# A change to a kernel

A Trainium2 kernel in raw Bass. Each change is traced through the code before it is run; then its result is given, and at the end why.

## The kernel

This version passes the check below. Parts that the changes do not touch are left out, as marked.

~~~python
from contextlib import ExitStack
import numpy as np
import concourse.bass as bass
from concourse import mybir
F32 = mybir.dt.float32
BF16 = mybir.dt.bfloat16
U32 = mybir.dt.uint32
ALU = mybir.AluOpType
ACT = mybir.ActivationFunctionType
AX = mybir.AxisListType
P = 128
B, S, D = 2, 1024, 128
# ... lines 13 to 18 left out
HID = 512
HC = HID // P
NH0, DH0, WIN = 4, 32, 64
KW = P + WIN
PADC = P * (T0 + 1)
E, TOPK, I = 8, 2, 352
NH1, DH1 = 16, 8
DC = 64
NB = 512
EPS = 1e-5
PACK_A = [("woT", D), ("wqT", D), ("wkT", D), ("wvT", D), ("ident", P), ("headmask", NH0), ("b1row", HID),
          ("b2row", D), ("alpha", 1), ("theta", 1), ("b1col", HC), ("b2col", 1), ("ones", 1), ("masks", 3 * KW), ("ones3", P),
          ("w1T", HID), ("w2", HID), ("w2T", HID)]
# ... lines 32 to 45 left out
        self.sem, self.n = sem, 0
# ... lines 47 to 58 left out
        def sem(name):
            return ctx.enter_context(nc.semaphore(name))
# ... lines 61 to 63 left out
        def w(name):
            for off, t in held:
                if name in off:
                    a, n = off[name]
                    return t[:, a:a + n]
# ... lines 69 to 74 left out
        ps = ctx.enter_context(nc.psum_tensor("ps", [P, 8, NB], F32))
# ... lines 76 to 117 left out
def residual_norm(nc, sems, ident, ps, X, Y, mv, XNT, epsc, number, out=None):
    NJ = TT // 4
    with ExitStack() as c:
# ... lines 121 to 130 left out
        four = [slice(4 * j, 4 * j + 4) for j in range(NJ)]
        @block.vector
        def _(dve):
            own = RowStatistics(stats2, mv2, sems["x_summed"], sems["x_stats"], TT * number)
            def factors(j, src, std, rstd, shift, deviation, ready):
# ... lines 136 to 138 left out
                dve.scalar_tensor_tensor(out=shift[:, four[j], :], in0=src[:, four[j], 0:1], scalar=-1.0, in1=rstd[:, four[j], :],
                                         op0=ALU.mult, op1=ALU.mult).then_inc(sems[ready], 1)
            def factors_y(j):
                factors(j, mv, std, rstd, shift, "std_ready", "factors")
            def sum_x(j):
                for t in range(4 * j, 4 * j + 4):
                    dve.scalar_tensor_tensor(out=XP[:, t, :], in0=Y[:, t, :], scalar=rstd[:, t, :], in1=X[:, t, :],
                                             op0=ALU.mult, op1=ALU.add).then_inc(sems["xp_ready"], 1)
# ... lines 147 to 160 left out
            if out is None:
                factors_x(NJ - 1)
                at_least(dve, "factors2", 2 * NJ)
                for t in range(4 * (NJ - 1), TT):
                    dve.tensor_scalar(XN[:, t, :], XP[:, t, :], rstd2[:, t, :], shift2[:, t, :], ALU.mult,
                                      ALU.add).then_inc(sems["xn_last"], 1)
        @block.scalar
        def _(act):
            def scaled(dst, src, scale, bias, ready):
                for t in range(4 * j, 4 * j + 4):
                    act.activation(dst[:, t, :], src[:, t, :], ACT.Identity, bias=bias[:, t, :], scale=scale[:, t, :]).then_inc(sems[ready], 1)
# ... lines 172 to 211 left out
                    ins = pe.transpose(ps[:, t // 4, P * (t % 4):P * (t % 4 + 1)], XN[:, t, :], ident)
                    if t % 4 == 3:
                        ins.then_inc(sems["turned"], 1)
        @block.sync
        def _(sp):
            if out is not None:
                rows = out.rearrange("(t p) d -> p t d", p=P)
                for j in range(NJ):
                    at_least(sp, "x_ready", j + 1)
                    sp.dma_start(rows[:, four[j], :], X[:, four[j], :]).then_inc(sems["stored"], 16)
                at_least(sp, "stored", 16 * NJ)
def first_layer(nc, sem, w, ident, idb, ps, X, Y, y_stat, epsc, WA, WB, packA, packB, x_in, mem,
                loaded_a, loaded_b, loaded_x):
    SCALE = 1.0 / float(np.sqrt(DH0).astype(np.float32))
    with ExitStack() as c0:
        def sb(name, shape, dt=F32):
            return c0.enter_context(nc.sbuf_tensor(name, shape, dt))
        XT = sb("XT", [P, PADC])
        OT = sb("OT", [P, ROWS])
        dzsum = sb("dzsum", [P, HID])
        errsum = sb("errsum", [P, D])
        G1, G2 = ps[:, 6, :], ps[:, 7, :]
        with ExitStack() as c:
            def sbi(name, shape, dt=F32):
                return c.enter_context(nc.sbuf_tensor(name, shape, dt))
            XR = sbi("XR", [P, T0, D])
            XN = sbi("XN", [P, T0, D])
            KM = sbi("KM", [P, NH0, PADC])
            QT = sbi("QT", [P, PADC])
            V = sbi("V", [P, T0 + 1, D])
            masks = sbi("masks", [P, 3, 2, KW], BF16)
            ones_b = sbi("ones_b", [P, P], BF16)
            stats, mv = sbi("stats", [P, T0, 6]), sbi("mv", [P, T0, 2])
            std, rstd = sbi("std", [P, T0, 1]), sbi("rstd", [P, T0, 1])
            b1s = sbi("b1s", [P, HID], BF16)
            b1t = sbi("b1t", [P, 2, HID])
            b1h = sbi("b1h", [P, 2, HID], BF16)
            nwoT = sbi("nwoT", [P, D])
            mem_in, dve_done, var_ready, std_ready = (sem("mem_in"), sem("l0_dve_done"), sem("l0_var_ready"),
# ... lines 251 to 258 stand in the diff
            with nc.Block() as block:
                @block.sync
                def _(sp):
                    sp.dma_start(XR[NPM:P, 0, :], x_in[0:NPM, :]).then_inc(loaded_x, 16)
                    sp.dma_start(XR[:, 1:8, :], x_in[NPM:NPM + 7 * P, :].rearrange("(t p) d -> p t d", p=P)).then_inc(loaded_x, 16)
                    sp.dma_start(XR[0:NPM, 8, :], x_in[S - NPM:S, :]).then_inc(loaded_x, 16)
                    sp.dma_start(XR[:, 9:T0, :], x_in[S:TOK, :].rearrange("(t p) d -> p t d", p=P)).then_inc(loaded_x, 16)
                    for t, a, b in OWN:
                        sp.dma_start(XR[a:b, t, :], mem).then_inc(loaded_x, 16)
                        sp.dma_start(XN[a:b, t, :], mem).then_inc(mem_in, 16)
                    sp.dma_start(X[:, :, :], x_in.rearrange("(t p) d -> p t d", p=P)).then_inc(x_in_ready, 16)
                    sp.dma_start(WB[:, :], packB).then_inc(loaded_b, 16)
                @block.gpsimd
                def _(pool):
                    pool.memset(epsc[:, :], EPS).then_inc(pool_init, 1)
                    pool.memset(XT[:, 0:NPM], 0.0).then_inc(x_padded, 1)
                    pool.memset(XT[:, PADC - NPM:PADC], 0.0).then_inc(x_padded, 1)
                    pool.memset(b1s[:, :], 0.0).then_inc(pool_init, 1)
                    pool.memset(dzsum[:, :], 0.0).then_inc(pool_init, 1)
                    pool.memset(errsum[:, :], 0.0).then_inc(pool_init, 1)
                    pool.wait_ge(loaded_a, 16)
                    pool.tensor_copy(idb[:, :], ident).then_inc(cast, 1)
                    pool.tensor_copy(ones_b[:, :], w("ones3")).then_inc(cast, 1)
                    for n in range(2):
                        pool.tensor_copy(masks[:, :, n, :], w("masks").rearrange("p (m k) -> p m k", m=3)).then_inc(cast, 1)
                    pool.wait_ge(cast, 4)
                @block.vector
                def _(dve):
                    chain = Count(dve_done)
                    dve.wait_ge(loaded_x, 16 * 6)
                    dve.wait_ge(dve_done, norm_statistics(dve, chain, XR, T0, stats, mv))
                    dve.nop().then_inc(var_ready, 1)
                    dve.wait_ge(std_ready, 1)
                    dve.wait_ge(dve_done, chain.add(dve.reciprocal(rstd[:, :, :], std[:, :, :])))
                    for t in range(T0):
                        a, b = {0: (NPM, P), 8: (0, NPM)}.get(t, (0, P))
# ... lines 295 to 307 stand in the diff
                    chain.add(dve.tensor_copy(b1s[0:1, :], b1h[0:1, 0, :]))
                    dve.wait_ge(dve_done, chain.add(dve.tensor_tensor(b1t[:, 0, :], b1, b1h[:, 0, :], ALU.subtract)))
                    dve.wait_ge(dve_done, chain.add(dve.tensor_copy(b1h[:, 1, :], b1t[:, 0, :])))
                    chain.add(dve.tensor_copy(b1s[32:33, :], b1h[32:33, 1, :]))
# ... lines 312 to 317 stand in the diff
                    act.wait_ge(pool_init, 1)
                    act.wait_ge(var_ready, 1)
                    act.activation(std[:, :, :], mv[:, :, 1:2], ACT.Sqrt, bias=epsc[:, :]).then_inc(std_ready, 1)
                    for j in range(5):
                        act.wait_ge(turned, j + 1)
                        n = NB if j < 4 else P
                        act.activation(XT[:, NPM + NB * j:NPM + NB * j + n], ps[:, j % 2, 0:n], ACT.Copy).then_inc(xt_ready, 1)
                    act.wait_ge(loaded_a, 16)
                    for j in range(5):
                        n = NB if j < 4 else PADC - 4 * NB
# ... lines 328 to 345 stand in the diff
                    pe.wait_ge(mem_in, 32)
                    for t in range(T0):
                        pe.wait_ge(xn_ready, t + 1)
                        if t % 4 == 0 and t >= 8:
                            pe.wait_ge(xt_ready, t // 4 - 1)
                        ins = pe.transpose(ps[:, (t // 4) % 2, P * (t % 4):P * (t % 4 + 1)], XN[:, t, :], ident)
                        if t % 4 == 3 or t == T0 - 1:
                            ins.then_inc(turned, 1)
                    pe.wait_ge(x_padded, 2)
                    for j in range(5):
                        n = NB if j < 4 else PADC - 4 * NB
# ... lines 357 to 369 stand in the diff
                            ins.then_inc(v_ready, 1)
            Pm = sbi("Pm", [P, NH0, KW])
            PTA, PTB = sbi("PTA", [P, NH0, P]), sbi("PTB", [WIN, NH0, P])
            nmax, rowsum, rinv = sbi("nmax", [P, 2, NH0]), sbi("rowsum", [P, NH0]), sbi("rinv", [P, NH0])
            nbias = sbi("nbias", [P, NH0])
            rwide = sbi("rwide", [P, NH0, DH0])
            Osb = sbi("Osb", [P, P])
            Th, H2, U, W2 = sbi("Th", [P, HID]), sbi("H2", [P, HID]), sbi("U", [P, HID]), sbi("W2", [P, HID])
            dz = sbi("dz", [P, HID])
            hT, err, errT = sbi("hT", [P, HC, P]), sbi("err", [P, D]), sbi("errT", [P, P])
            names = ("s_ready nmax_ready nbias_ready p_ready rwide_ready pt_ready pta_out ptb_out o_ready osb_ready ot_ready "
                     "z_ready th_ready h_ready ht_ready ht_out err_psum err_ready errt_psum errt_ready dh_ready "
                     "dz_ready g1_done g2_done sums_done u_done w_done sum_e").split()
            q = {n: sem("l0_" + n) for n in names}
            SB = (0, 1)
            OB, ZB, HB, EB = 2, 3, 4, 5
            with nc.Block() as block:
                @block.tensor
                def _(pe):
                    pe.wait_ge(cast, 4)
                    for s in range(T0 + 2):
                        t, g, l = s, s - 1, s - 2
                        if t < T0:
                            m = 1 if t == 0 else 2 if t == 8 else 0
                            if t:
                                pe.wait_ge(q["pta_out"], t)
                                pe.wait_ge(q["ptb_out"], t)
                            for k in range(2):
                                dst = ps[:, SB[k], 0:2 * KW]
                                pe.matmul(dst, QT[:, NPM + P * t:NPM + P * (t + 1)],
                                          KM[:, 2 * k:2 * k + 2, P * t:P * t + KW], start=True, stop=False)
                                ins = pe.matmul(dst, idb[:, :], masks[:, m, :, :], start=False, stop=True)
                            ins.then_inc(q["s_ready"], 1)
                        if 0 <= g < T0:
                            if g:
                                pe.wait_ge(q["dz_ready"], g)
                            xt = XT[:, NPM + P * g:NPM + P * (g + 1)]
                            pe.matmul(ps[:, ZB, :], xt, w("w1T"), start=True, stop=False)
                            pe.matmul(ps[:, ZB, :], ones_b[:, :], b1s[:, :], start=False, stop=True).then_inc(q["z_ready"], 1)
                        if 0 <= l < T0:
                            pe.wait_ge(q["dz_ready"], l + 1)
                            pe.matmul(G1, XN[:, l, :], dz[:, :], start=(l == 0), stop=(l == T0 - 1)).then_inc(q["g1_done"], 1)
                        if 0 <= g < T0:
                            pe.wait_ge(q["h_ready"], g + 1)
                            if g:
                                pe.wait_ge(q["ht_out"], g)
                            for k in range(HC):
# ... lines 417 to 424 stand in the diff
                        if 0 <= g < T0:
                            pe.wait_ge(q["ht_out"], g + 1)
                            pe.wait_ge(q["ot_ready"], g + 1)
                            if g:
                                pe.wait_ge(q["errt_ready"], g)
                            for k in range(HC):
                                pe.matmul(ps[:, EB, 0:D], hT[:, k, :], w("w2T")[:, P * k:P * (k + 1)], start=(k == 0), stop=False)
                            pe.matmul(ps[:, EB, 0:D], OT[:, P * g:P * (g + 1)], nwoT[:, :], start=False, stop=True).then_inc(q["err_psum"], 1)
                        if t < T0:
                            pe.wait_ge(q["rwide_ready"], t + 1)
                            if t:
                                pe.wait_ge(q["ot_ready"], t)
                            pe.matmul(ps[:, OB, P:2 * P], rwide[:, :, :].rearrange("p h d -> p (h d)"), ident,
                                      start=True, stop=True)
                            pe.wait_ge(q["pta_out"], t + 1)
                            pe.wait_ge(q["ptb_out"], t + 1)
                            for h in range(NH0):
                                hs = slice(DH0 * h, DH0 * (h + 1))
                                pe.matmul(ps[hs, OB, 0:P], V[:, t, hs], PTA[:, h, :], start=True, stop=False)
                            for h in range(NH0):
                                hs = slice(DH0 * h, DH0 * (h + 1))
                                ins = pe.matmul(ps[hs, OB, 0:P], V[0:WIN, t + 1, hs], PTB[:, h, :], start=False, stop=True,
                                                tile_position=(0, DH0 * h))
                            ins.then_inc(q["o_ready"], 1)
                        if 0 <= g < T0:
                            pe.wait_ge(q["err_ready"], g + 1)
                            pe.transpose(ps[:, EB, P:2 * P], err[:, :], ident).then_inc(q["errt_psum"], 1)
                            pe.matmul(G2, err[:, :], H2[:, :], start=(g == 0), stop=(g == T0 - 1)).then_inc(q["g2_done"], 1)
                            pe.wait_ge(q["errt_ready"], g + 1)
                            pe.wait_ge(q["h_ready"], g + 1)
                            pe.matmul(ps[:, ZB, :], errT[:, :], w("w2"), start=True, stop=True).then_inc(q["dh_ready"], 1)
                @block.scalar
                def _(act):
                    for s in range(T0 + 1):
                        t, g = s, s - 1
                        if 0 <= g < T0:
                            act.wait_ge(q["z_ready"], g + 1)
                            if g:
                                act.wait_ge(q["w_done"], g)
                            act.activation(Th[:, :], ps[:, ZB, :], ACT.Tanh, scale=0.5).then_inc(q["th_ready"], 1)
                        if t < T0:
                            act.wait_ge(q["nbias_ready"], t + 1)
                            if t:
                                act.wait_ge(q["pt_ready"], NH0 * t)
                                act.wait_ge(q["rwide_ready"], t)
                            for h in range(NH0):
                                act.activation(Pm[:, h, :], ps[:, SB[h // 2], KW * (h % 2):KW * (h % 2 + 1)], ACT.Exp,
                                               bias=nbias[:, h:h + 1], scale=SCALE,
                                               accum_out=rowsum[:, h:h + 1]).then_inc(q["p_ready"], 1)
                        if 0 <= g < T0:
                            act.wait_ge(q["ht_ready"], g + 1)
                            if g:
                                act.wait_ge(q["err_psum"], g)
                            act.activation(hT[:, :, :], ps[:, HB, :].rearrange("p (k n) -> p k n", k=HC), ACT.Copy,
                                           scale=0.5).then_inc(q["ht_out"], 1)
                        if t < T0:
                            act.wait_ge(q["pt_ready"], NH0 * (t + 1))
                            if t:
                                act.wait_ge(q["o_ready"], t)
                            act.activation(PTB[:, :, :], ps[0:WIN, SB[1], :].rearrange("p (k n) -> p k n", k=NH0),
                                           ACT.Copy).then_inc(q["ptb_out"], 1)
                        if 0 <= g < T0:
                            act.wait_ge(q["errt_psum"], g + 1)
                            if g:
                                act.wait_ge(q["dh_ready"], g)
                            act.activation(errT[:, :], ps[:, EB, P:2 * P], ACT.Copy).then_inc(q["errt_ready"], 1)
                        if t < T0:
                            act.wait_ge(q["o_ready"], t + 1)
                            if t:
                                act.wait_ge(q["ot_ready"], t)
                            act.activation(Osb[:, :], ps[:, OB, 0:P], ACT.Copy).then_inc(q["osb_ready"], 1)
                @block.vector
                def _(dve):
                    dve.wait_ge(x_in_ready, 16)
                    for s in range(T0 + 1):
                        t, g = s, s - 1
                        if t < T0:
                            dve.wait_ge(q["s_ready"], t + 1)
                            if t:
                                dve.wait_ge(q["nbias_ready"], t)
                                dve.wait_ge(q["p_ready"], NH0 * t)
                            for k in range(2):
                                dve.tensor_reduce(nmax[:, t % 2, 2 * k:2 * k + 2], ps[:, SB[k], 0:2 * KW].rearrange("p (h k) -> p h k", h=2),
                                                  AX.X, ALU.max, negate=True).then_inc(q["nmax_ready"], 1)
                            dve.wait_ge(q["nmax_ready"], 2 * (t + 1))
                            dve.tensor_scalar(nbias[:, :], nmax[:, t % 2, :], SCALE, None, ALU.mult).then_inc(q["nbias_ready"], 1)
                        if 0 <= g < T0:
                            dve.wait_ge(q["th_ready"], g + 1)
                            if g:
                                dve.wait_ge(q["g2_done"], g)
                                dve.wait_ge(q["ht_ready"], g)
                            dve.scalar_tensor_tensor(out=H2[:, :], in0=Th[:, :], scalar=1.0, in1=ps[:, ZB, :],
                                                     op0=ALU.add, op1=ALU.mult).then_inc(q["h_ready"], 1)
                            dve.wait_ge(q["h_ready"], g + 1)
                            dve.scalar_tensor_tensor(out=U[:, :], in0=Th[:, :], scalar=1.0, in1=H2[:, :],
                                                     op0=ALU.subtract, op1=ALU.mult).then_inc(q["u_done"], 1)
                        if t < T0:
                            dve.wait_ge(q["p_ready"], NH0 * (t + 1))
                            dve.reciprocal(rinv[:, :], rowsum[:, :]).then_inc(q["sum_e"], 1)
                            dve.wait_ge(q["sum_e"], t + 1)
                            if t:
                                dve.wait_ge(q["o_ready"], t)
                            dve.tensor_copy(rwide[:, :, :], rinv[:, :].unsqueeze(2).to_broadcast([P, NH0, DH0])).then_inc(q["rwide_ready"], 1)
                            dve.wait_ge(q["pt_ready"], NH0 * (t + 1))
                            dve.tensor_copy(PTA[:, :, :], ps[:, SB[0], :].rearrange("p (k n) -> p k n", k=NH0)).then_inc(q["pta_out"], 1)
                        if 0 <= g < T0:
                            dve.wait_ge(q["err_psum"], g + 1)
                            if g:
                                dve.wait_ge(q["g2_done"], g)
                                dve.wait_ge(q["sums_done"], 2 * g)
                            dve.tensor_tensor(err[:, :], ps[:, EB, 0:D], w("b2row"), ALU.add).then_inc(q["err_ready"], 1)
                            dve.wait_ge(q["u_done"], g + 1)
                            if g:
                                dve.wait_ge(q["dz_ready"], g)
                            dve.scalar_tensor_tensor(out=W2[:, :], in0=Th[:, :], scalar=2.0, in1=U[:, :],
                                                     op0=ALU.mult, op1=ALU.subtract).then_inc(q["w_done"], 1)
                        if t < T0:
                            dve.wait_ge(q["osb_ready"], t + 1)
                            dve.tensor_tensor(OT[:, P * t:P * (t + 1)], Osb[:, :], ps[:, OB, P:2 * P], ALU.mult).then_inc(q["ot_ready"], 1)
                        if 0 <= g < T0:
                            dve.wait_ge(q["dh_ready"], g + 1)
                            dve.wait_ge(q["w_done"], g + 1)
                            if g:
                                dve.wait_ge(q["g1_done"], g)
                                dve.wait_ge(q["sums_done"], 2 * g)
                            dve.scalar_tensor_tensor(out=dz[:, :], in0=W2[:, :], scalar=2.0, in1=ps[:, ZB, :],
                                                     op0=ALU.add, op1=ALU.mult).then_inc(q["dz_ready"], 1)
                @block.gpsimd
                def _(pool):
                    for g in range(T0):
                        if g:
                            pool.wait_ge(q["sums_done"], 2 * g)
                        pool.wait_ge(q["err_ready"], g + 1)
                        pool.tensor_tensor(errsum[:, :], errsum[:, :], err[:, :], ALU.add).then_inc(q["sums_done"], 1)
                        pool.wait_ge(q["dz_ready"], g + 1)
                        pool.tensor_tensor(dzsum[:, :], dzsum[:, :], dz[:, :], ALU.add).then_inc(q["sums_done"], 1)
        updated_mlp(nc, sem, w, ident, ps, XT, OT, dzsum, errsum, G1, G2, Y, y_stat, loaded_b)
def updated_mlp(nc, sem, w, ident, ps, XT, OT, dzsum, errsum, G1, G2, Y, y_stat, loaded_b):
    with ExitStack() as c:
# ... lines 564 to 566 left out
        w1n, w2n = sb("w1n", [P, HID]), sb("w2n", [P, HID])
        w1k, w2k = sb("w1k", [P, HID]), sb("w2k", [P, HID])
        g2s = sb("g2s", [P, HID])
# ... lines 570 to 576 left out
        z_ready, h_ready, swa_psum, swa_ready, mem_psum, mem_ready = (sem("um_z_ready"), sem("um_h_ready"), sem("um_swa_psum"),
# ... lines 578 to 583 left out
        with nc.Block() as block:
            @block.vector
            def _(dve):
                chain = Count(dve_done)
                chain.add(dve.tensor_scalar(keep[:, :], w("alpha"), -1.0, 1.0, ALU.mult, ALU.add))
                for n in range(3):
                    chain.add(dve.tensor_scalar(nth[:, n:n + 1], w("theta"), -0.5 ** n, None, ALU.mult))
                dve.tensor_copy(g2s[:, :], G2).then_inc(g2s_ready, 1)
                dve.wait_ge(dve_done, chain.n)
                chain.add(dve.tensor_scalar(w1k[:, :], w("w1T"), keep[:, :], None, ALU.mult))
                chain.add(dve.tensor_scalar(w2k[:, :], w("w2T"), keep[:, :], None, ALU.mult))
                chain.add(dve.tensor_scalar(b1k[:, :], w("b1col"), keep[:, :], None, ALU.mult))
                chain.add(dve.tensor_scalar(b2k[:, :], w("b2col"), keep[:, :], None, ALU.mult))
                dve.wait_ge(dve_done, chain.n)
                dve.scalar_tensor_tensor(out=w1n[:, :], in0=G1, scalar=nth[:, 2:3], in1=w1k[:, :],
                                         op0=ALU.mult, op1=ALU.add).then_inc(new_ready, 1)
                dve.wait_ge(bsum_ready, 1)
                dve.scalar_tensor_tensor(out=b1n[:, :], in0=ps[:, 0, 0:HC], scalar=nth[:, 2:3], in1=b1k[:, :],
                                         op0=ALU.mult, op1=ALU.add).then_inc(new_ready, 1)
                dve.scalar_tensor_tensor(out=b2n[:, :], in0=ps[:, 0, HC:HC + 1], scalar=nth[:, 0:1], in1=b2k[:, :],
                                         op0=ALU.mult, op1=ALU.add).then_inc(new_ready, 1)
                dve.wait_ge(g2t_ready, 1)
                dve.scalar_tensor_tensor(out=w2n[:, :], in0=ps[:, 1, :], scalar=nth[:, 1:2], in1=w2k[:, :],
                                         op0=ALU.mult, op1=ALU.add).then_inc(new_ready, 1)
                for j in range(NJ):
# ... lines 609 to 615 left out
                    dve.scalar_tensor_tensor(out=a1[:, :], in0=t1[:, :], scalar=1.0, in1=swaT[:, :],
                                             op0=ALU.add, op1=ALU.mult).then_inc(a_done, 1)
                    dve.wait_ge(tanh_ready, 2 * j + 2)
                    dve.wait_ge(mem_ready, j + 1)
                    dve.scalar_tensor_tensor(out=a2[:, :], in0=t2[:, :], scalar=1.0, in1=memT[:, :],
                                             op0=ALU.add, op1=ALU.mult).then_inc(a_done, 1)
# ... lines 622 to 632 left out
            def _(pe):
# ... lines 634 to 641 left out
                def z_of(j):
                    for k in range(HC):
                        if j:
                            pe.wait_ge(h_ready, HC * (j - 1) + k + 1)
                        pe.matmul(ps[:, k, :], w1n[:, P * k:P * (k + 1)], XT[:, NPM + cols[j]:NPM + cols[j] + NB],
                                  start=True, stop=True).then_inc(z_ready, 1)
# ... lines 648 to 654 left out
                for j in range(NJ):
                    if j:
                        pe.wait_ge(mem_ready, j)
                    for k in range(HC):
                        pe.wait_ge(h_ready, HC * j + k + 1)
# ... lines 660 to 679 left out
            def _(act):
                def y_of(j):
                    act.wait_ge(turned, j + 1)
                    act.activation(Y[:, 4 * j:4 * j + 4, :], ps[:, 6, :].rearrange("p (t d) -> p t d", d=D), ACT.Copy,
                                   scale=0.5).then_inc(y_ready, 1)
                act.wait_ge(new_ready, 4)
                for j in range(NJ):
                    for k in range(HC):
                        act.wait_ge(z_ready, HC * j + k + 1)
                        if j and k == 0:
                            act.wait_ge(mem_psum, j)
                        act.activation(hT[:, k, :], ps[:, k, :], ACT.Silu, bias=b1n[:, k:k + 1]).then_inc(h_ready, 1)
# ... lines 692 to 699 left out
                    act.activation(t1[:, :], ps[:, 6, :], ACT.Tanh, scale=0.5).then_inc(tanh_ready, 1)
                    act.wait_ge(g_psum, 2 * j + 2)
                    act.activation(t2[:, :], ps[:, 7, :], ACT.Tanh, scale=0.5).then_inc(tanh_ready, 1)
# ... lines 703 to 708 left out
def experts(nc, sem, w, ident, ps, XNT, Y, y_stat, loaded_b, WC, packC, loaded_c):
    with ExitStack() as c:
# ... lines 711 to 717 left out
        with nc.Block() as block:
# ... lines 719 to 732 left out
            def _(dve):
# ... lines 734 to 748 left out
                then(dve.tensor_tensor(w2[:, :, :], ee[:, :, :], w1[:, :, :], ALU.mult))
                then(dve.tensor_copy(IF[:, :, :], I8[:, :, 0:2]))
                no = w("expert_no").unsqueeze(1).to_broadcast([P, TT, E])
                for k, (cc, CC, ww) in enumerate(((c1, C1, w1), (c2, C2, w2))):
                    then(dve.tensor_tensor(cc[:, :, :], IF[:, :, k:k + 1].to_broadcast([P, TT, E]), no, ALU.is_equal))
                    then(dve.tensor_tensor(CC[:, :, :], cc[:, :, :], ww[:, :, :].to_broadcast([P, TT, E]), ALU.mult))
# ... lines 755 to 761 left out
        ct_psum, ct_out, comb_out, cb_ready, gu_ready, silu_ready, cw_ready, mixed, h_ready, down_done, yt_out, turned, y_out = (
            sem("ex_" + n) for n in ("ct_psum ct_out comb_out cb_ready gu_ready silu_ready cw_ready mixed h_ready down_done yt_out "
                                     "turned y_out").split())
# ... lines 765 to 779 left out
        with nc.Block() as block:
            @block.tensor
            def _(pe):
                pe.transpose(ps[:, TB, 0:P], COMB[:, :, :].rearrange("p t e -> p (t e)"), ident).then_inc(ct_psum, 1)
                def gate_up(i, ch):
# ... lines 785 to 787 left out
                    wait(pe, h_ready, u_reader(i, ch))
                    pe.matmul(ps[:, GB + ch % 2, :], wg[:, P * ch:P * (ch + 1)], x, start=True, stop=True)
                    pe.matmul(ps[:, UB + ch % 4, :], wu[:, P * ch:P * (ch + 1)], x, start=True, stop=True).then_inc(gu_ready, 1)
                def down(i, ch):
                    wait(pe, h_ready, NC * i + ch + 1)
# ... lines 793 to 821 left out
            def _(act):
# ... lines 823 to 832 left out
                def body(i, first):
                    for ch in range(NC):
                        n = NC * i + ch
                        wait(act, gu_ready, n + 1)
                        wait(act, h_ready, n - 1)
# ... lines 838 to 848 left out
            def _(pool):
                def body(i):
                    for ch in range(NC):
# ... lines 852 to 855 left out
                        wait(pool, h_ready, n - 1)
                        pool.tensor_tensor(cw[:, ch % 2, :], sg[:, ch % 2, :], CB[:, e, :], ALU.mult).then_inc(cw_ready, 1)
# ... lines 858 to 861 left out
            def _(dve):
                def body(i, first, last):
                    for ch in range(NC):
# ... lines 865 to 867 left out
                        if rest:
# ... lines 869 to 871 left out
                            dve.tensor_tensor(cw[a:b, ch % 2, :], sg[a:b, ch % 2, :], CB[a:b, e, :], ALU.mult).then_inc(mixed, 1)
# ... lines 873 to 875 left out
                        dve.tensor_tensor(h[:, ch % 2, :], cw[:, ch % 2, :], ps[:, UB + ch % 4, :], ALU.mult).then_inc(h_ready, 1)
# ... lines 877 to 890 left out
            def _(sp):
# ... lines 892 to 895 left out
                def body(i):
                    for e in range(E):
                        wait(sp, cb_ready, 16 * (E * i + e))
                        wait(sp, h_ready, NC * (i - 1) + last_chunk(e) + 1)
# ... lines 900 to 904 left out
def second_attention(nc, sem, w, ident, idb, ps, XNT, Y, y_stat, loaded_c):
    NG = B * NH1 // 4
    KC = S // P
    SCALE = 1.0 / float(np.sqrt(np.float32(NH1 + DC + DC)))
# ... lines 909 to 911 left out
    with ExitStack() as c0:
# ... lines 913 to 925 left out
        def stack_rows(pool, n):
            for k, (dst, a, b, value) in enumerate(((QS, 64, MR, 0.0), (KS, 64, MR, 0.0), (KS, MR, KR, 1.0))):
                pool.wait_ge(rows_set, 1 + 3 * n + k)
                pool.memset(dst[a:b, n, :, :], value).then_inc(rows_set, 1)
        def stack(sp, g):
# ... lines 931 to 933 left out
            for i in range(3):
                rows = slice(3 * DH1 * i, 3 * DH1 * (i + 1))
# ... lines 936 to 938 left out
        with ExitStack() as c:
# ... lines 940 to 945 left out
            ct_psum, ct_ready, q_psum, k_psum, v_psum, q_read, k_read, v_read, dve_done = (
                sem("sp_" + n) for n in "ct_psum ct_ready q_psum k_psum v_psum q_read k_read v_read dve_done".split())
            qk_ready, first_part, rest_ready, second_part, split = (
                sem("sp_" + n) for n in "qk_ready first_part rest_ready second_part split".split())
            NJ = TOK // NB
            with nc.Block() as block:
# ... lines 952 to 984 left out
                def _(act):
# ... lines 986 to 990 left out
                    for j in range(NJ):
                        if j + 1 < NJ:
                            compressed(j + 1)
                        for k in range(2):
                            u = 2 * j + k
                            act.wait_ge(qk_ready, u + 1)
# ... lines 997 to 1001 left out
                def _(dve):
                    chain = Count(dve_done)
                    def third_part(u):
                        dve.wait_ge(second_part, u + 1)
                        dve.tensor_tensor(SPL[:, (u // 2) % 2, u % 2, 2, :], rest[:, u % 2, :], SPL[:, (u // 2) % 2, u % 2, 1, :],
                                          ALU.subtract).then_inc(split, 1)
                    dve.wait_ge(rows_set, 1)
                    for j in range(NJ):
                        pos = slice(NB * (j % 2), NB * (j % 2 + 1))
                        cos, sin = w("cos")[:, pos], w("sin")[:, pos]
                        for k, (bank, psum, read, bs) in enumerate((((1, 2, 3), q_psum, q_read, ("b_uq", "b_qr", "b_qr_sw")),
# ... lines 1013 to 1015 left out
                            wait(dve, qk_ready, u)
                            chain.add(dve.scalar_tensor_tensor(out=r1[:, :], in0=ps[:, bank[1], :], scalar=w(bs[1]), in1=cos,
                                                               op0=ALU.add, op1=ALU.mult))
                            n = chain.add(dve.scalar_tensor_tensor(out=r2[:, :], in0=ps[:, bank[2], :], scalar=w(bs[2]), in1=sin,
                                                                   op0=ALU.add, op1=ALU.mult))
# ... lines 1021 to 1025 left out
                            dve.tensor_tensor(qk[:, u % 2, :], r3[:, :], r2[:, :], ALU.add).then_inc(qk_ready, 1)
# ... lines 1027 to 1029 left out
                            wait(dve, split, u - 1)
# ... lines 1031 to 1041 left out
                    dve.wait_ge(split, 2 * NJ)
                    dve.wait_ge(v_read, NJ)
                @block.sync
                def _(sp):
                    for j in range(NJ):
                        b, pos = j // 2, slice(NB * (j % 2), NB * (j % 2 + 1))
                        for k, parts in enumerate((parts_q, parts_k)):
                            sp.wait_ge(split, 2 * j + k + 1)
# ... lines 1050 to 1061 left out
        (st_used, pv_done, s_ready, smax_done, ms_ready, vg_ready, ou_ready, turned, small_done,
         rd_ready) = (sem("sm_" + n) for n in
                              "st_used pv_done s_ready smax_done ms_ready vg_ready ou_ready turned small_done rd_ready".split())
# ... lines 1065 to 1076 left out
        def item_count(g, k, half=1):
            return 2 * (IT * g + 3 + k) + half + 1
        def slot_count(g, s, half=1, last=False):
            return item_count(g, items(last).index(("scores", s // 4, s % 4)), half)
# ... lines 1081 to 1096 left out
        with nc.Block() as block:
# ... lines 1098 to 1120 left out
            def _(pe):
# ... lines 1122 to 1164 left out
                def body(g, first, last):
                    s = 0
                    for k, (kind, kc, h) in enumerate(items(last)):
# ... lines 1168 to 1195 left out
            def _(act):
# ... lines 1197 to 1204 left out
                def body(g, first, last):
                    s = 0
                    for k, (kind, kc, h) in enumerate(items(last)):
# ... lines 1208 to 1211 left out
                        for n in range(2):
                            act.wait_ge(st_ready, at + n)
                            wait(act, pv_done, SLOTS * g + 4 * (kc - 2) + 2 * (n + 1))
                            act.activation(PR[:, kc % 2, h, NB * n:NB * (n + 1)], ps[:, ST + n, :], ACT.Exp,
                                           scale=SCALE).then_inc(st_used, 1)
# ... lines 1217 to 1228 left out
            def _(dve):
# ... lines 1230 to 1250 left out
                def divide(g, n):
# ... lines 1252 to 1256 left out
                    dve.tensor_tensor(ATT[:, bass.ds(g // 4, 1), 4 * n:4 * n + 4, bass.ds(g % 4, 1), :].rearrange("p o q r (h d) -> p (o q r) h d", h=4),
                                      sums[:, :, :, 0:DH1], rd.to_broadcast([P, 4, 4, DH1]), ALU.mult).then_inc(rd_ready, 1)
# ... lines 1259 to 1308 left out
def channel_mix(nc, sem, w, ident, ps, XNT, Y, y_stat):
    NJ = TOK // NB
    with ExitStack() as c:
# ... lines 1312 to 1318 left out
        rk_ready, r_out, k_out, ka_ready, v_ready, o_ready, turned, y_ready = (
            sem("cm_" + n) for n in "rk_ready r_out k_out ka_ready v_ready o_ready turned y_ready".split())
        with nc.Block() as block:
            @block.vector
            def _(dve):
                dve.tensor_scalar(om[:, 0:1], w("mu_r"), -1.0, 1.0, ALU.mult, ALU.add).then_inc(one_minus, 1)
                dve.tensor_scalar(om[:, 1:2], w("mu_k"), -1.0, 1.0, ALU.mult, ALU.add).then_inc(one_minus, 1)
                dve.wait_ge(one_minus, 2)
                dve.wait_ge(zero, 4)
                for b in range(B):
                    for n, dst in enumerate((pr, pk)):
                        dve.tensor_scalar(dst[:, S * b + 1:S * (b + 1)], XNT[:, S * b:S * (b + 1) - 1], om[:, n:n + 1], None,
                                          ALU.mult).then_inc(shifted, 1)
                for b in range(B):
                    for h in range(2):
                        a = S * b + NB * h
                        dve.wait_ge(shifted, 2 * (b + 1))
                        for mu, p, x in (("mu_r", pr, xr), ("mu_k", pk, xk)):
                            dve.scalar_tensor_tensor(out=x[:, a:a + NB], in0=XNT[:, a:a + NB], scalar=w(mu), in1=p[:, a:a + NB],
                                                     op0=ALU.mult, op1=ALU.add).then_inc(mixed, 1)
                for j in range(NJ):
                    dve.wait_ge(k_out, j + 1)
                    wait(dve, v_ready, j - 1)
                    dve.tensor_tensor(ka[:, j % 2, :], kr[:, j % 2, :], kr[:, j % 2, :], ALU.mult).then_inc(ka_ready, 1)
                    dve.wait_ge(v_ready, j + 1)
                    dve.wait_ge(r_out, j + 1)
                    wait(dve, turned, j - 1)
                    dve.tensor_tensor(o[:, j % 2, :], r[:, j % 2, :], ps[:, 4 + j % 2, :], ALU.mult).then_inc(o_ready, 1)
# ... lines 1347 to 1358 left out
            def _(pe):
                def rk(j):
                    pe.wait_ge(mixed, 2 * (j + 1))
                    wait(pe, r_out, j - 1)
                    wait(pe, k_out, j - 1)
# ... lines 1364 to 1366 left out
                for j in range(NJ):
# ... lines 1368 to 1371 left out
                    pe.matmul(ps[:, 4 + j % 2, :], w("W_vT"), ka[:, j % 2, :], start=True, stop=True).then_inc(v_ready, 1)
# ... lines 1373 to 1378 left out
            def _(act):
                for j in range(NJ):
                    act.wait_ge(rk_ready, j + 1)
                    wait(act, ka_ready, j - 1)
                    act.activation(kr[:, j % 2, :], ps[:, 2 + j % 2, :], ACT.Relu).then_inc(k_out, 1)
# ... lines 1384 to 1397 left out
def _layout(x):
# ... lines 1399 to 1408 left out
    b1row = np.zeros((P, HID), np.float32)
    b1row[[0, 32, 64]] = g["L0_attn_b1"]
    masks, ones3 = _constants()
    a = {
# ... lines 1413 to 1415 left out
        "headmask": (np.arange(P)[:, None] // DH0 == np.arange(NH0)).astype(np.float32),
        "b1row": b1row, "b2row": rows(g["L0_attn_b2"]), "alpha": rows(g["L0_attn_alpha"]), "theta": rows(g["L0_attn_theta"]),
        "b1col": g["L0_attn_b1"].reshape(HC, P).T, "b2col": col(g["L0_attn_b2"]), "ones": np.ones((P, 1), np.float32),
        "w1T": g["L0_attn_w1"].T, "w2": g["L0_attn_w2"],
        "w2T": g["L0_attn_w2"].T.reshape(HC, P, D).transpose(1, 0, 2).reshape(P, HID),
# ... lines 1421 to 1467 left out
~~~

## The check

Each version is built for the chip and then run in the instruction-level simulator with its race detector on. The run must end, and the outputs must be finite and agree with the reference within bounds. A version can fail by a data race, a semaphore race, a deadlock, NaN or inf, wrong values, a read of memory that it has not written, or a refusal by the build. The simulator fills memory that was never written with NaN and refuses most reads of bytes that still belong to an earlier tile. The race detector takes semaphore waits and drains, with what follows from them, as order. Queue order serves between TensorE's matmuls and transposes, except in the row-tile case below; on another engine it does not order a compute instruction's write after an earlier compute instruction's read, whatever the distance. It also counts as data races, when nothing orders them, two engines on one PSUM bank and 32-partition quadrant, reads included; two matmuls from different row tiles of one tiling mode into one bank and quadrant; and two Pool instructions in which different Q7 cores both read or both write the same 16 partitions, the cores being counted from each operand's start partition. A wait on an engine's compute instruction covers its earlier compute instructions. Most reads of SBUF or PSUM bytes last written under another tensor's name are refused, padding included.

## Change 1, to the kernel above

~~~diff
--- before.py
+++ after.py
@@ -251,8 +251,8 @@
                                                       sem("l0_std_ready"))
             x_padded = sem("x_padded")
             xn_ready, turned, xt_ready = sem("l0_xn_ready"), sem("l0_turned"), sem("l0_xt_ready")
-            qk_ready, q_out, k_out, v_ready, v_out = (sem("qk_ready"), sem("q_out"), sem("k_out"), sem("v_ready"),
-                                                      sem("v_out"))
+            qk_ready, q_out, k_out, k_out_dve, v_ready, v_out, v_out_dve = (
+                sem(n) for n in "qk_ready q_out k_out k_out_dve v_ready v_out v_out_dve".split())
             x_in_ready, cast = sem("x_in_ready"), sem("l0_cast")
             pool_init = sem("pool_init")
             OWN = [(0, 0, NPM), (8, NPM, P)]
@@ -295,13 +295,6 @@
                         dve.tensor_scalar(XN[a:b, t, :], XR[a:b, t, :], mv[a:b, t, 0:1], rstd[a:b, t, :],
                                           ALU.subtract, ALU.mult).then_inc(xn_ready, 1)
                     dve.wait_ge(loaded_a, 16)
-                    for j in range(5):
-                        dve.wait_ge(qk_ready, 2 * j + 2)
-                        n = NB if j < 4 else PADC - 4 * NB
-                        dve.wait_ge(k_out, 4 * j + 2)
-                        for h in (2, 3):
-                            dve.tensor_scalar(KM[:, h, NB * j:NB * j + n], ps[:, 4 + j % 2, 0:n],
-                                              w("headmask")[:, h:h + 1], None, ALU.mult).then_inc(k_out, 1)
                     dve.wait_ge(pool_init, 2)
                     b1 = w("b1row")
                     dve.wait_ge(dve_done, chain.add(dve.tensor_copy(b1h[:, 0, :], b1)))
@@ -312,6 +305,17 @@
                     dve.wait_ge(dve_done, chain.add(dve.tensor_tensor(b1t[:, 1, :], b1t[:, 0, :], b1h[:, 1, :], ALU.subtract)))
                     dve.wait_ge(dve_done, chain.add(dve.tensor_copy(b1s[64:65, :], b1t[64:65, 1, :])))
                     dve.wait_ge(dve_done, chain.add(dve.tensor_scalar(nwoT[:, :], w("woT"), -1.0, None, ALU.mult)))
+                    for j in range(5):
+                        dve.wait_ge(qk_ready, 2 * j + 2)
+                        n = NB if j < 4 else PADC - 4 * NB
+                        dve.wait_ge(k_out, 2 * (j + 1))
+                        for h in (2, 3):
+                            dve.tensor_scalar(KM[:, h, NB * j:NB * j + n], ps[:, 4 + j % 2, 0:n],
+                                              w("headmask")[:, h:h + 1], None, ALU.mult).then_inc(k_out_dve, 1)
+                    for j in (1, 3):
+                        dve.wait_ge(v_ready, j + 1)
+                        dve.tensor_copy(V[:, 4 * j:4 * j + 4, :], ps[:, 6 + j % 2, :].rearrange("p (t d) -> p t d", d=P)).then_inc(v_out_dve, 1)
+                    dve.wait_ge(v_out_dve, 2)
                 @block.scalar
                 def _(act):
                     act.dma_start(WA[:, :], packA).then_inc(loaded_a, 16)
@@ -328,18 +332,16 @@
                         act.wait_ge(qk_ready, 2 * j + 1)
                         act.activation(QT[:, NB * j:NB * j + n], ps[:, 2 + j % 2, 0:n], ACT.Copy).then_inc(q_out, 1)
                         act.wait_ge(qk_ready, 2 * j + 2)
-                        if j:
-                            act.wait_ge(k_out, 4 * j)
                         for h in (0, 1):
                             act.activation(KM[:, h, NB * j:NB * j + n], ps[:, 4 + j % 2, 0:n], ACT.Copy,
                                            scale=w("headmask")[:, h:h + 1]).then_inc(k_out, 1)
-                    for j in range(5):
+                    for j in (0, 2, 4):
                         act.wait_ge(v_ready, j + 1)
                         m = min(4, T0 + 1 - 4 * j)
                         act.activation(V[:, 4 * j:4 * j + m, :],
                                        ps[:, 6 + j % 2, 0:m * P].rearrange("p (t d) -> p t d", d=P),
                                        ACT.Copy).then_inc(v_out, 1)
-                    act.wait_ge(v_out, 5)
+                    act.wait_ge(v_out, 3)
                 @block.tensor
                 def _(pe):
                     pe.wait_ge(loaded_a, 16)
@@ -357,13 +359,14 @@
                         pe.wait_ge(xt_ready, min(j + 1, 5))
                         if j >= 2:
                             pe.wait_ge(q_out, j - 1)
-                            pe.wait_ge(k_out, 4 * (j - 1))
+                            pe.wait_ge(k_out, 2 * (j - 1))
+                            pe.wait_ge(k_out_dve, 2 * (j - 1))
                         pe.matmul(ps[:, 2 + j % 2, 0:n], w("wqT"), XT[:, NB * j:NB * j + n], start=True, stop=True).then_inc(qk_ready, 1)
                         pe.matmul(ps[:, 4 + j % 2, 0:n], w("wkT"), XT[:, NB * j:NB * j + n], start=True, stop=True).then_inc(qk_ready, 1)
                     for t in range(T0 + 1):
                         j = t // 4
                         if t % 4 == 0 and j >= 2:
-                            pe.wait_ge(v_out, j - 1)
+                            pe.wait_ge(v_out if j % 2 == 0 else v_out_dve, j // 2)
                         ins = pe.matmul(ps[:, 6 + j % 2, P * (t % 4):P * (t % 4 + 1)], XT[:, P * t:P * (t + 1)], w("wvT"),
                                         start=True, stop=True)
                         if t % 4 == 3 or t == T0:
@@ -417,8 +420,8 @@
                                 ins = pe.transpose(ps[:, HB, P * k:P * (k + 1)], H2[:, P * k:P * (k + 1)], ident)
                             ins.then_inc(q["ht_ready"], 1)
                         if t < T0:
-                            pe.wait_ge(q["p_ready"], NH0 * (t + 1))
                             for h in range(NH0):
+                                pe.wait_ge(q["p_ready"], NH0 * t + max(h + 1, 2))
                                 pe.transpose(ps[:, SB[0], P * h:P * (h + 1)], Pm[:, h, 0:P], ident)
                             for h in range(NH0):
                                 pe.transpose(ps[0:WIN, SB[1], P * h:P * (h + 1)], Pm[:, h, P:KW], ident).then_inc(q["pt_ready"], 1)
~~~

### Trace

1. Hunks in the diff's order.
   - Semaphores: the tuple gains `k_out_dve` and `v_out_dve`.
   - DVE: the loop over `KM[:, 2:4]` (banks 4 and 5) leaves its place before `pool_init`.
   - DVE: that loop returns after the `nwoT` write, waits `k_out >= 2*(j+1)` and increments `k_out_dve`. New copies fill V for j = 1, 3 from bank 7 on `v_out_dve`, with a last wait for 2.
   - ACT: the wait `k_out, 4*j` goes, the V loop keeps j = 0, 2, 4, and the last wait becomes 3.
   - PE: the wait before projection j is split into `k_out` and `k_out_dve`, both at 2*(j-1). The V wait picks a semaphore by parity at j // 2.
   - PE, second block: the transposes of Pm into bank 0 wait `NH0*t + max(h+1, 2)`, each head in turn.

2. Names and sizes. Seven targets stand left of the unpacking and the string holds seven words in the same order. T0 is left out, but `XR[:, 9:T0, :]` takes the S rows from S to TOK = B*S, which is 8 tiles, so T0 = 17. PADC = 128*18 = 2304, and piece j = 4 has 2304 - 2048 = 256 columns. NPM = 64 follows from `XR[NPM:P, 0, :]` being filled with `x_in[0:NPM, :]`. Two more semaphores add to a list whose full length is not printed, and no printed line gives a total.

3. PE against the readers of banks 4 and 5. PE writes `ps[:, 4 + j % 2, 0:n]` freely at j = 0 and 1.
   - At j = 2 it waits `k_out >= 2` and `k_out_dve >= 2`. ACT has then read piece 0 twice and DVE twice.
   - At j = 3 the values are 4 and 4, so piece 1 is read out of bank 5.
   - At j = 4 they are 6 and 6, so piece 2 is out of bank 4.
   
   Each semaphore has one incrementing engine, so no count can be made up of the other engine's progress. The Q banks keep `q_out, j - 1`.

4. Can ACT and DVE read one K bank together now that ACT lost `act.wait_ge(k_out, 4 * j)`? Piece 0: ACT reads bank 4 for heads 0 and 1, giving k_out = 2. DVE passes `k_out >= 2` and reads bank 4. ACT goes on to piece 1, in bank 5. ACT returns to bank 4 only for piece 2, behind `qk_ready >= 6`. That sixth increment is on the K matmul of j = 2, which PE issues after `k_out_dve >= 2`, so DVE has left piece 0. For piece 3, `qk_ready >= 8` stands behind `k_out_dve >= 4`; for piece 4, `qk_ready >= 10` stands behind 6. In the other direction, DVE enters piece j after ACT has finished it, by `k_out >= 2*(j+1)`. The removed wait is replaced through PE on every trip that returns to a bank.

5. Contents of KM. ACT writes heads 0 and 1, DVE heads 2 and 3, over columns 512j to 512j + n, with the last piece ending at 2304. The byte ranges are disjoint. DVE reads headmask after `dve.wait_ge(loaded_a, 16)`, which stays ahead of the moved loop.

6. The moved DVE work. The b1 splitting waits `pool_init >= 2`; Pool increments that on epsc and then on b1s, both before its own wait on loaded_a. This needs nothing from PE or ACT. Values of `dve_done` are unchanged, since neither the KM instructions nor the V copies belong to the chain. The b1h, b1t and nwoT lines keep their waits, and the KM loop shares no bytes with them.

7. V evacuation. The 18 tiles give v_ready increments at t = 3, 7, 11, 15, 17, five in all. PE's waits are:
   - j = 2: `v_out >= 1`, ACT's copy of group 0 out of bank 6.
   - j = 3: `v_out_dve >= 1`, DVE's copy of group 1 out of bank 7.
   - j = 4: `v_out >= 2`, ACT's copy of group 2 out of bank 6.
   
   ACT touches only bank 6 and DVE only bank 7, each after `v_ready >= j + 1`, so PE has by then finished group j, and in this block it returns to that bank only behind these waits.

8. Operands of the new copy. `ps[:, 7, :]` is 512 fp32, viewed as [128, 4, 128]. V[:, 4:8, :] and V[:, 12:16, :] have the same shape. VectorE may read PSUM and write SBUF. ACT fills tiles 0-3, 8-11 and 16-17 with m = 4, 4, 2, so all 18 tiles are written once.

9. Is there a cycle? PE projection 4 needs DVE's K piece 2, which needs ACT's piece 2 and qk_ready 6, already issued. DVE finishes piece 4 after ACT's piece 4 and only then waits for V group 1. PE at V group 3 waits for that copy, which depends on v_ready 2, raised earlier. ACT's group 4 waits v_ready 5, behind PE's v_out 2 and behind group 3. The chain always points backwards.

10. End of the block. ACT waits `v_out >= 3`, which is its exact total and covers its earlier KM and QT writes. DVE waits `v_out_dve >= 2`, also its exact total, covering KM. The next block's reads of KM and V then rely on the block boundary, as do those of QT and nwoT.

11. Second block, bank 0. Exp for heads 0 and 1 reads `SB[0]`, for heads 2 and 3 `SB[1]`, from `ps[:, SB[h // 2], ...]`. With t = 0 the transposes wait 2, 2, 3, 4; with t = 5 they wait 22, 22, 23, 24; with t = 16, 66, 66, 67, 68. Could transpose 0 overwrite scores still needed in bank 0? At 4t + 2 both ACT reads of bank 0 are complete, and the maximum without the `max` would have been 1, which would collide with head 1's read. DVE's `tensor_reduce` on both banks ended before `nbias_ready`, hence before any p_ready of this t. Of the two score banks, ACT meanwhile reads bank 1 only.

12. Bank 1 in the same step. Its transposes follow the h = 3 wait of 4t + 4 in PE's program, so all Exp reads of bank 1 are finished. Pm head h is written before its own transpose by `h + 1`; ACT writing head 2 touches other bytes than the reads of heads 0 and 1.

13. Reuse of Pm. ACT at t + 1 waits `pt_ready >= 4(t+1)`. Those increments sit on the bank 1 transposes, which come after the bank 0 ones on PE; the Trainium skill's TensorE page says matmuls complete in program order, so the unsignalled reads of Pm are covered. DVE's PTA copy uses the same count before it reads bank 0.

14. Weighing. No race, cycle, unwritten byte or wrong count appears. The riskiest new accesses are ACT's reads of a K bank without its own wait on DVE, closed by `pe.wait_ge(k_out_dve, 2 * (j - 1))` ahead of qk_ready, and the early bank 0 transposes, closed by `max(h + 1, 2)`. The version is expected to pass, with the unseen semaphore total as a small remaining doubt.

Verdict before the run: it passes the check (chance of passing: 95 in 100).

### Result

The version passed the check.

## Why change 1 passed

A near version failed with a data race:

~~~text
PsumBankConflict: PSUM bank conflict (core 0): DVE READ(ps) and the earlier Activation READ(ps) both use PSUM bank 4, partitions 0-31, and nothing orders them: the earlier instruction is Activation instruction #10 and engine DVE is only synchronized with Activation instructions through #5.
Prior Instruction I-209 : ACT Activation out=[dt.float32@KM_set+2304:[[9216, 128], [1, 512]]] in=[dt.float32@ps_set+2048:[[4096, 128], [1, 512]], 0, dt.float32@WA_set+641:[[3532, 128], [1, 1]], 0] func=ActivationFunctionType.Copy  update:S[k_out]++1
[cut]
~~~

From that version to this one (the hunks that bear on the fault; 5 others are left out):

~~~diff
--- before.py
+++ after.py
@@ -309,4 +309,5 @@
                         dve.wait_ge(qk_ready, 2 * j + 2)
                         n = NB if j < 4 else PADC - 4 * NB
+                        dve.wait_ge(k_out, 2 * (j + 1))
                         for h in (2, 3):
                             dve.tensor_scalar(KM[:, h, NB * j:NB * j + n], ps[:, 4 + j % 2, 0:n],
~~~

Without the shared counter, ACT and DVE could most easily meet on a K bank. Both read `ps[:, 4 + j % 2, 0:n]`, and `qk_ready >= 2 * j + 2` only tells each that PE has finished.

The line `dve.wait_ge(k_out, 2 * (j + 1))` lets DVE in after ACT's two reads of piece j. In the other direction ACT has no wait of its own. It reaches the same bank at piece j + 2 behind a `qk_ready` increment that PE raises only after `pe.wait_ge(k_out_dve, 2 * (j - 1))`, taken at the later j.

The near version lacked the `k_out` wait. Its message names bank 4 and an ACT read into `KM_set+2304` with scale `WA_set+641`, which is head 1 of piece 0. DVE was synchronized with Activation only through #5, and that read is #10. The DVE read is likely the piece 0 `tensor_scalar`, since the message does not print it.

The rule that two engines' reads of one bank and quadrant conflict comes from the message and the check. The Trainium skill's PSUM page gives the same hazard for ScalarE and VectorE reads on trn2. The five other hunks between the two versions are not printed; the listing presents them as not bearing on the fault.

The trace in hindsight. The forecast was right. Step 4 decided it: DVE enters piece j by `k_out >= 2*(j+1)`, and ACT's return to a bank goes through PE's `k_out_dve` wait. The near run confirms the first half only; the lack of a direct ACT wait is supported by this version's pass. The counts hold on recounting: K waits 2, 4, 6; V waits 1, 1, 2; transpose waits 66, 66, 67, 68 at t = 16. The pass settles the open doubt over the semaphore total in step 2. T0 and NPM were worked out from printed DMA shapes, their definitions being left out. Step 10 rested on the block boundary. Behaviour on the chip is not run.

To carry over. When a semaphore shared by two PSUM readers is split per engine, check for each bank that each reader is still ordered after the other, for example directly or through the writer, since the producer's ready count does not keep two readers apart unless the producer raised it after waiting for the other reader.
